# A change to a kernel

A Trainium2 kernel in Tile. Each change is traced through the code before it is run; then its result is given, and at the end why.

## The inputs

The reference program's inputs, by name, type and shape:

~~~text
L0_attn_x: float32 [8, 1024, 512]
L0_attn_W1: float32 [512, 3072]
L0_attn_b1: float32 [3072]
L0_attn_W2: float32 [1024, 512]
L0_attn_b2: float32 [512]
L0_attn_init_h: float32 [1024]
L0_ffn_gate_w: float32 [512, 32]
L0_ffn_shared_gate_w: float32 [512, 1024]
L0_ffn_shared_up_w: float32 [512, 1024]
L0_ffn_shared_down_w: float32 [1024, 512]
L0_ffn_routed_gate_w: float32 [32, 512, 1024]
L0_ffn_routed_up_w: float32 [32, 512, 1024]
L0_ffn_routed_down_w: float32 [32, 1024, 512]
~~~

## The kernel

This version passes the check below. Parts that the changes do not touch are left out, as marked.

~~~python
from contextlib import ExitStack
import concourse.bass as bass
import concourse.tile as tile
from concourse import mybir
from concourse.masks import make_identity
from concourse._compat import with_exitstack
FP = mybir.dt.float32
I32 = mybir.dt.int32
AF = mybir.ActivationFunctionType
ALU = mybir.AluOpType
AX = mybir.AxisListType
ET = mybir.EngineType
DRAM = bass.MemoryType.DRAM
PSUM = bass.MemoryType.PSUM
P = 128
T = 512
NT = T // P
BL = 32
NA = P // BL
C = 384
CT = C // P
WIDTHS = (
# ... lines 23 to 25 left out
EPS = 1e-5
# ... lines 27 to 44 left out
):
    nc = tc.nc
    B, S, H = x.shape
    N = B * S
    DI = init_h.shape[0]
    E, _, I = rgate_w.shape
    KH = H // P
    NJ = DI // P
    NI = I // P
    NTILE = N // P
    NCHUNK = N // T
    CPS = S // T
    assert len(WIDTHS) == E and max(WIDTHS) <= C and list(WIDTHS) == sorted(WIDTHS, reverse=True)
    KOV = -(-(N - WIDTHS[-1]) // C)
    least = [sum(w + 1 for w in WIDTHS[E - m :]) for m in range(1, E + 1)]
    MAXOV = max(m + 1 + (N - n) // C for m, n in enumerate(least) if n <= N)
    NCOL = (E + MAXOV) * CT
    HA = H // NA
    xf = x.rearrange("b s h -> (b s) h")
    of = out.rearrange("b s h -> (b s) h")
    const = ctx.enter_context(tc.tile_pool(name="const", bufs=1))
    dram = ctx.enter_context(tc.tile_pool(name="dram", bufs=1, space=DRAM))
    xnd = dram.tile([N, H], FP, name="xnd")
    rec1 = dram.tile([N + 1, H], FP, name="rec1")
    rec2 = dram.tile([N + 1, 3 * H], FP, name="rec2")
    def work(name):
        return pools["work"].tile([P, 512], FP, tag="w", name=name)
    pools = {}
    ident = const.tile([P, P], FP, name="ident")
    make_identity(nc, ident)
    ones = const.tile([P, P], FP, name="ones")
    nc.vector.memset(ones, 1.0)
    upper = const.tile([P, P], FP, name="upper")
# ... lines 78 to 82 left out
    def iota(name, n, step, base, cm=0):
        tf = const.tile([P, n], FP, name=name)
        def fill():
            ti = const.tile([P, n], I32, name=name + "_i", tag="iota_i")
            nc.gpsimd.iota(ti, pattern=[[step, n]], base=base, channel_multiplier=cm)
            nc.vector.tensor_copy(tf, ti)
        later.append(fill)
        return tf
    NIO = max(NCOL, P)
# ... lines 92 to 95 left out
    wid = const.tile([P, E], FP, name="wid")
    def widths(first, last):
        for e in range(first, last):
            nc.vector.memset(wid[:, e : e + 1], float(WIDTHS[e]))
    tok = iota("tok", NTILE, P, 0, cm=1)
    mhalf = const.tile([P, NT], FP, name="mhalf")
    nc.vector.memset(mhalf, -0.5)
    gw = const.tile([P, KH, E], FP, name="gw")
    b2b = const.tile([P, H], FP, name="b2b")
    piece = const.tile([P, 1], FP, name="piece")
    carry = const.tile([P, NJ], FP, name="carry")
    rank = const.tile([P, NTILE], FP, name="rank")
    emax = const.tile([P, NTILE], FP, name="emax")
    ovexp = const.tile([P, MAXOV], I32, name="ovexp")
    nov = const.tile([P, 1], I32, name="nov")
    eid = const.tile([P, E], I32, name="eid")
    def expert(where):
        e = nc.values_load(
            where, engines=[ET.SP], min_val=0, max_val=E - 1,
            skip_runtime_bounds_check_because="the numbers of experts, or a count of them, clamped",
        )
        return [w[bass.ds(e, 1)].rearrange("o a b -> (o a) b") for w in (rgate_w, rup_w, rdown_w)]
    class Chunk:
        def __init__(self, alloc, alloc_w, name, cols, fours, width, w_src, whole=False, direct=True):
            self.whole = whole
            self.direct = direct
            self.alloc, self.alloc_w, self.name, self.w_src = alloc, alloc_w, name, w_src
            self.width, self.cols, self.fours = width, cols, fours
            self.wt, self.src = [], None
            self.tiles = [
                (t, min(P, width - t * P)) for t in range(-(-width // P))
            ]
        def weight(self, tag):
            q = "gud".index(tag)
            w = self.alloc_w([P, KH * I], f"{self.name}_w{tag}")
            w = w.rearrange("p (k f) -> p k f", k=(KH, KH, NI)[q])
            self.src = self.src or self.w_src()
            rows = "(k p) f -> p k f" if tag == "d" else "(p k) f -> p k f"
            nc.sync.dma_start(out=w, in_=self.src[q].rearrange(rows, p=P))
            self.wt.append(w)
        def weights(self):
            for tag in "gud":
                self.weight(tag)
# ... lines 139 to 156 left out
        def gather_rest(self):
            self.rest = []
            for t, n in self.tiles:
                r = self.alloc([P, 3 * H], "rest", f"{self.name}_rest{t}")
                nc.gpsimd.indirect_dma_start(
                    out=r[:n, :], out_offset=None, in_=rec2[:, :],
                    in_offset=bass.IndirectOffsetOnAxis(ap=self.cols(t)[:n, :], axis=0),
                )
                self.rest.append(r)
# ... lines 166 to 191 left out
            def down(j, h):
                for m in range(KH):
                    nc.tensor.matmul(
                        accs[m][:, :W], lhsT=wd[:, j, m * P : (m + 1) * P], rhs=h[:, :W],
                        start=(j == 0), stop=(j == NI - 1),
                    )
# ... lines 198 to 205 left out
                            start=(k == 0), stop=(k == KH - 1),
                        )
                sig = alloc([P, C], "sig", f"{name}_sig{j}")
                nc.scalar.activation(sig[:, :W], g[:, :W], AF.Sigmoid)
                h = alloc([P, C], "h", f"{name}_h{j}")
                nc.vector.tensor_tensor(sig[:, :W], sig[:, :W], g[:, :W], ALU.mult)
                nc.vector.tensor_tensor(h[:, :W], sig[:, :W], u[:, :W], ALU.mult)
                if last is not None:
                    down(*last)
                last = (j, h)
                for step in between.get(j, ()):
                    step()
            down(*last)
            if self.direct:
                self.yT = alloc([P, KH, C], "yT", f"{name}_yT")
                for m in range(KH):
                    if m % 2:
                        nc.vector.tensor_copy(self.yT[:, m, :W], accs[m][:, :W])
                    else:
                        nc.scalar.copy(self.yT[:, m, :W], accs[m][:, :W])
                return
            nb = -(-W // BL)
            self.yT = alloc([P, C // BL, KH, BL], "yT", f"{name}_yT")
            for m in range(KH):
                nc.vector.transpose(
                    self.yT[:, :nb, m, :],
                    accs[m][:, : nb * BL].rearrange("p (b c) -> p b c", c=BL),
                )
        def store(self):
            nb = -(-self.width // BL)
            self.y = ydram[next(yturn) % len(ydram)]
            rows = self.y.rearrange("(b c) (a d) -> a c b d", c=BL, a=NA)
            for a in range(NA):
                nc.sync.dma_start(
                    out=rows[a, :, :nb, :],
                    in_=self.yT[a * BL : (a + 1) * BL, :nb].rearrange("p b m r -> p b (m r)"),
                )
        def fetch(self):
            rows, self.y = self.y, []
            for t, n in self.tiles:
                y = self.alloc([P, H], "y", f"{self.name}_y{t}")
                nc.sync.dma_start(out=y[:n, :], in_=rows[t * P : t * P + n, :])
                self.y.append(y)
        def sums(self, t):
            if t >= len(self.tiles):
                return
            n = self.tiles[t][1]
            name, alloc, r = self.name, self.alloc, self.rest[t]
            z = r[:n, 2 * H :]
            if self.direct:
                y = work(f"{name}_tb{t}")
                for m in range(KH):
                    nc.tensor.transpose(
                        y[:n, m * P : (m + 1) * P], self.yT[:, m, t * P : t * P + n], ident
                    )
                nc.vector.tensor_tensor(z, y[:n, :], z, ALU.add)
            else:
                zv = z.rearrange("p (m a r) -> p m a r", a=NA, r=BL)
                y = self.y[t][:n, :].rearrange("p (a m r) -> p m a r", a=NA, r=BL)
                nc.vector.tensor_tensor(zv, y, zv, ALU.add)
            sg = alloc([P, H], "s", f"{name}_s{t}")
            nc.scalar.activation(sg[:n, :], z, AF.Sigmoid)
            self.gate = getattr(self, "gate", {})
            self.gate[t] = z, sg
        def bias(self, t):
            if t < len(self.tiles):
                n, r = self.tiles[t][1], self.rest[t]
                nc.vector.tensor_tensor(r[:n, H : 2 * H], r[:n, H : 2 * H], b2b[:n, :], ALU.add)
        def finish(self, t):
            if t >= len(self.tiles):
                return
            n, col, r = self.tiles[t][1], self.cols(t), self.rest[t]
            z, sg = self.gate[t]
            nc.vector.tensor_tensor(z, z, sg[:n, :], ALU.mult)
            nc.vector.tensor_tensor(z, z, r[:n, H : 2 * H], ALU.mult)
            nc.vector.tensor_tensor(z, z, r[:n, :H], ALU.add)
            nc.gpsimd.indirect_dma_start(
                out=of[:, :], out_offset=bass.IndirectOffsetOnAxis(ap=col[:n, :], axis=0),
                in_=z, in_offset=None, bounds_check=N - 1, oob_is_err=False,
            )
    accs = []
    ydram = [dram.tile([C, H], FP, name=f"ydram{q}") for q in range(3)]
    yturn = iter(range(E))
    NW = 7
    turn = iter(range(3 * E))
    def alloc_w(shape, name):
        i = next(turn) % NW
        return pools["wa" if i < 4 else "wb"].tile(shape, FP, tag=f"w{i}", name=name)
    def alloc2(shape, tag, name):
        bufs = {"xs": 2 * CT, "xsT": 2, "sig": 2, "h": 3, "y": 3, "s": 2, "yT": 2, "rest": CT + 2}
        pool = pools["in" if tag in ("xs", "xsT") else "by"]
        return pool.tile(shape, FP, tag=tag, name=name, bufs=bufs[tag])
    chunks = [
        Chunk(
            alloc2, alloc_w, f"e{e}",
            lambda t, e=e: pools["idx"][:, e * CT + t : e * CT + t + 1],
            lambda t, b, e=e: pools["fours"][:, b, e * CT + t : e * CT + t + 1],
            WIDTHS[e], lambda e=e: expert(eid[0:1, e : e + 1]), e == 0, e == E - 1,
        )
        for e in range(E)
    ]
    NP = DI // (2 * P)
    JOBS = [
        (int(pair), kind)
        for word in "0fih 1fih 0gu 2fih 1gu 3fih 2gu 3gu".split()
        for pair, kinds in [(word[0], word[1:])] for kind in kinds
    ]
    JC = len(JOBS)
    SC = 7 * JC
    NJOB = NCHUNK * JC
    HT = T // 2
    KQ = KH // 2
    cols = {
        "f": (W1, DI), "i": (W1, 2 * DI), "h": (W1, 0), "g": (sgate_w, 0), "u": (sup_w, 0),
    }
    sdram = [dram.tile([P, 4 * KQ * P], FP, name=f"sdram{q}") for q in range(JC)]
    c1 = ExitStack()
    hp = c1.enter_context(tc.tile_pool(name="hp", bufs=1))
    xp = c1.enter_context(tc.tile_pool(name="xp", bufs=5))
    op = c1.enter_context(tc.tile_pool(name="op", bufs=1))
    sm = c1.enter_context(tc.tile_pool(name="sm", bufs=2))
    one = c1.enter_context(tc.tile_pool(name="one", bufs=1))
    ps_u = c1.enter_context(tc.tile_pool(name="ps_u", bufs=1, space=PSUM))
    pools["work"] = c1.enter_context(tc.tile_pool(name="ps_p", bufs=1, space=PSUM))
    order = ExitStack()
    order.enter_context(tc.manual_schedule())
    cj = ExitStack()
    jp = cj.enter_context(tc.tile_pool(name="jp", bufs=2, side="right"))
    ps_b = cj.enter_context(tc.tile_pool(name="ps_b", bufs=3, space=PSUM, side="right"))
    ps_x = cj.enter_context(tc.tile_pool(name="ps_x", bufs=1, space=PSUM, side="right"))
    now = 0
    steps = {}
    def at(slot, what, *args):
        assert slot >= now
        steps.setdefault(slot, []).append(lambda: what(*args))
    xnTs = {}
    class Prep:
        def __init__(self, c):
            self.c = c
            self.xs = {}
        def load(self, t):
            i = self.c * NT + t
            x_t = xp.tile([P, H], FP, tag="x", name=f"x{i}")
            nc.sync.dma_start(out=x_t, in_=xf[i * P : (i + 1) * P, :])
            self.xs[t] = x_t
        def stats(self, t):
            i = self.c * NT + t
            if t == 0:
                self.mv = sm.tile([P, NT, 2], FP, tag="mv", name=f"mv{self.c}")
                self.rs = sm.tile([P, NT], FP, tag="rs", name=f"rs{self.c}")
            st = sm.tile([P, 6], FP, tag="st", name=f"st{i}")
            nc.vector.bn_stats(st, self.xs[t])
            nc.vector.bn_aggr(self.mv[:, t, :], st)
        def variance(self, t, n):
            nc.vector.tensor_scalar(
                self.rs[:, t : t + n], self.mv[:, t : t + n, 1], EPS, None, ALU.add
            )
        def spread(self, t, n):
            rs = self.rs[:, t : t + n]
            nc.gpsimd.tensor_tensor(rs, rs, mhalf[:, :n], ALU.pow)
        def keep(self):
            rows = slice(self.c * T, (self.c + 1) * T)
            nc.sync.dma_start(out=rec2[rows, :H], in_=xf[rows, :])
        def normal(self, t):
            nc.vector.tensor_scalar(
                self.xs[t], self.xs[t], self.mv[:, t, 0:1], self.rs[:, t : t + 1],
                ALU.subtract, ALU.mult,
            )
        def store(self, t):
            i = (self.c * NT + t) * P
            nc.sync.dma_start(out=xnd[i : i + P, :], in_=self.xs[t])
        def pieces(self, t):
            i = (self.c * NT + t) * P
            x = self.xs[t] = xp.tile([P, NA, H // NA], FP, tag="x", name=f"xq{self.c * NT + t}")
            rows = xnd[i : i + P, :].rearrange("(b c) (a d) -> a c b d", c=BL, a=NA)
            for a in range(NA):
                nc.sync.dma_start(out=x[a * BL : (a + 1) * BL, :, :], in_=rows[a])
        def turn(self, t):
            if t == 0:
                xnTs[self.c] = jp.tile([P, KH, T], FP, tag="xnT", name=f"xnT{self.c}")
            nc.vector.transpose(
                xnTs[self.c][:, :, t * P : (t + 1) * P].rearrange("p k (b c) -> p b k c", c=BL),
                self.xs[t].rearrange("p b (r k) -> p b k r", k=KH),
            )
        def again(self, t):
            i = (self.c * NT + t) * P
            self.xs[t] = xp.tile([P, H], FP, tag="x", name=f"xr{self.c * NT + t}")
            nc.sync.dma_start(out=self.xs[t], in_=xnd[i : i + P, :])
        def transpose(self, t):
            if t == 0:
                xnTs[self.c] = jp.tile([P, KH, T], FP, tag="xnT", name=f"xnT{self.c}")
            if t > 1:
                tp = work(f"tp{self.c * NT + t}")
            else:
                tp = ps_x.tile([P, 512], FP, tag=f"x{t}", name=f"tp{t}")
            for k in range(KH):
                nc.tensor.transpose(
                    tp[:, k * P : (k + 1) * P], self.xs[t].rearrange("p (q k) -> p k q", k=KH)[:, k, :], ident
                )
            nc.scalar.copy(
                xnTs[self.c][:, :, t * P : (t + 1) * P],
                tp.rearrange("p (k q) -> p k q", k=KH),
            )
        def router(self):
            lgp = work(f"lgp{self.c}")
            for k in range(KH):
                nc.tensor.matmul(
                    lgp[k * E : (k + 1) * E, :], lhsT=gw[:, k, :], rhs=xnTs[self.c][:, k, :],
                    start=True, stop=True, tile_position=(0, k * E),
                )
            self.lgT = xp.tile([P, T], FP, tag="x", name=f"lgT{self.c}")
            nc.scalar.copy(self.lgT, lgp)
        def logits(self):
            self.ps = work(f"lgt{self.c}")
            for t in range(NT):
                nc.tensor.transpose(
                    self.ps[:, t * P : (t + 1) * P], self.lgT[:, t * P : (t + 1) * P], ident
                )
        def choose(self):
            c = self.c
            lg = self.lgT[:, : NT * E].rearrange("p (t e) -> p t e", t=NT)
            nc.vector.tensor_reduce(
                lg, self.ps.rearrange("p (t k e) -> p t e k", t=NT, k=KH), AX.X, ALU.add
            )
            self.top = top = sm.tile([P, NT], FP, tag="top", name=f"top{c}")
            nc.vector.tensor_reduce(top, lg, AX.X, ALU.max)
            oh = sm.tile([P, NT, E], FP, tag="oh", name=f"oh{c}")
            nc.vector.tensor_tensor(
                oh, lg, top.unsqueeze(2).to_broadcast([P, NT, E]), ALU.is_equal
            )
            nc.vector.tensor_tensor(
                oh, oh, desc.unsqueeze(1).to_broadcast([P, NT, E]), ALU.mult
            )
            nc.vector.tensor_reduce(emax[:, c * NT : (c + 1) * NT], oh, AX.X, ALU.max)
        def score(self):
            self.sc = sm.tile([P, NT], FP, tag="sc", name=f"sc{self.c}")
            nc.scalar.activation(self.sc, self.top, AF.Sigmoid)
        def scale(self, t):
            i = self.c * NT + t
            xn = self.xs.pop(t)
            nc.vector.tensor_scalar(xn, xn, self.sc[:, t : t + 1], None, ALU.mult)
            at(now + 2, lambda: nc.sync.dma_start(out=rec1[i * P : (i + 1) * P, :], in_=xn))
        def plan(self, g):
            g += 50 if self.c == 1 else 0
            for t in range(NT):
                at(g + 2 + 2 * t, self.load, t)
                at(g + 16 + 2 * t, self.stats, t)
                at(g + 32 + 2 * t, self.normal, t)
                at(g + 35 + 2 * t, self.store, t)
                at(g + 43 + 2 * t, self.pieces, t)
                at(g + 50 + 2 * t, self.turn, t)
                at(g + 72 + 2 * t, self.again, t)
                at(g + 86 + t, self.scale, t)
            at(g + 12, self.keep)
            at(g + 24, self.variance, 0, NT)
            at(g + 28, self.spread, 0, NT)
            at(g + 66, self.router)
            at(g + 72, self.logits)
            at(g + 76, self.choose)
            at(g + 80, self.score)
    first = Prep(0)
    for t in range(NT):
        first.load(t)
    vrow = const.tile([4 * NJ, P], FP, name="vrow")
    nc.sync.dma_start(out=vrow[0 : 3 * NJ, :], in_=b1.rearrange("(c p) -> c p", p=P))
    nc.sync.dma_start(out=vrow[3 * NJ :, :], in_=init_h.rearrange("(c p) -> c p", p=P))
    natural = {}
    def load(n):
        p, kind = JOBS[n % JC]
        src, base = cols[kind]
        base += p * 2 * P
        w = natural[n] = jp.tile([P, KH, 2 * P], FP, tag="nat", name=f"nat{n}", bufs=4)
        nc.sync.dma_start(
            out=w, in_=src[:, base : base + 2 * P].rearrange("(p k) f -> p k f", p=P)
        )
    for n in range(3):
        load(n)
    nc.sync.dma_start(out=gw, in_=gate_w.rearrange("(p k) e -> p k e", p=P))
    def zero_rows():
        for a in range(NA):
            nc.vector.memset(piece[a * BL : (a + 1) * BL, :], float(a))
        nc.sync.dma_start(out=b2b, in_=b2.unsqueeze(0).to_broadcast([P, H]))
        zrow = op.tile([1, H], FP, tag="ea", name="zrow")
        nc.vector.memset(zrow, 0.0)
        nc.gpsimd.dma_start(out=rec1[N : N + 1, :], in_=zrow)
        for q in range(3):
            nc.gpsimd.dma_start(out=rec2[N : N + 1, q * H : (q + 1) * H], in_=zrow)
    at(30, zero_rows)
    at(4, later[0])
    for k, fill in enumerate(later[1:]):
        at(36 + 4 * k, fill)
    for k in range(4):
        at(60 + 3 * k, widths, k * E // 4, (k + 1) * E // 4)
    def blocks(n):
        w = natural[n]
        return [w[:, k : k + KQ, m : m + P] for m in (0, P) for k in (0, KQ)]
    sums = {}
    def sum_tile(n):
        sums[n] = jp.tile([P, 4, KQ, P], FP, tag="sums", name=f"sums{n}", bufs=3)
    def combine(n, q):
        if q == 0:
            sum_tile(n)
        s = sums[n]
        A11, A12, A21, A22 = blocks(n)
        if q == 0:
            nc.gpsimd.tensor_tensor(s[:, 0], A21, A22, ALU.add)
        elif q == 1:
            nc.vector.tensor_tensor(s[:, 1], s[:, 0], A11, ALU.subtract)
        elif q == 3:
            nc.gpsimd.tensor_tensor(s[:, 3], A12, s[:, 1], ALU.subtract)
        else:
            nc.vector.tensor_tensor(s[:, 2], A11, A21, ALU.subtract)
    def save(n):
        nc.sync.dma_start(
            out=sdram[n % JC][:, :], in_=sums[n].rearrange("p s k f -> p (s k f)")
        )
    def fetch(n):
        sum_tile(n)
        nc.sync.dma_start(
            out=sums[n].rearrange("p s k f -> p (s k f)"), in_=sdram[n % JC][:, :]
        )
    for n in range(NJOB):
        if n >= 3:
            at(7 * (n - 2) + 2, load, n)
        if n >= JC:
            at(7 * (n - 2) + 4, fetch, n)
        else:
            for q, s in ((0, 0), (2, 2), (1, 4), (3, 7)):
                at(7 * n + s, combine, n, q)
            at(7 * n + 10, save, n)
    tsum = {}
    def t_sum(c, q):
        b = xnTs[c]
        B11, B12, B21, B22 = (
            b[:, k : k + KQ, m : m + HT] for k in (0, KQ) for m in (0, HT)
        )
        o = jp.tile([P, KQ, HT], FP, tag=f"t{q}", name=f"t{q}_{c}", bufs=1)
        l, r = {
            1: lambda: (B12, B11), 2: lambda: (B22, tsum[c, 1]),
            3: lambda: (B22, B12), 4: lambda: (B21, tsum[c, 2]),
        }[q]()
        nc.vector.tensor_tensor(o, l, r, ALU.subtract)
        tsum[c, q] = o
    for c in range(1, NCHUNK):
        for q, s in ((1, -5), (2, -2), (3, 3), (4, 8)):
            at(SC * c + s, t_sum, c, q)
    outs, banks = {}, {}
    def out_of(n):
        c, q = divmod(n, JC)
        p, kind = JOBS[q]
        outs[n] = jp.tile([P, 2, T], FP, tag="out", name=f"{kind}{c}_{p}", bufs=7)
        return outs[n]
    def bias(n, block):
        p, kind = JOBS[n % JC]
        col = "hfi".index(kind) * NJ + 2 * p + block
        return vec[:, col : col + 1]
    def plain(n, s):
        kind = JOBS[n % JC][1]
        for m in (s, s + 1) if s == 6 else (s,):
            block, k = divmod(m, KH)
            if k == 0 and n:
                banks[n, block] = ps_b.tile([P, 512], FP, tag="b", name=f"b{block}_{n}")
            ps = banks[n, block]
            part = slice(0 if n else HT, T)
            nc.tensor.matmul(
                ps[:, part], lhsT=natural[n][:, k, block * P : (block + 1) * P],
                rhs=xnTs[0][:, k, part], start=(k == 0), stop=(k == KH - 1),
            )
            if k == KH - 1:
                o = outs[n] if block else out_of(n)
                if kind in "gu":
                    nc.scalar.copy(o[:, block, :], ps)
                else:
                    nc.scalar.activation(o[:, block, :], ps, AF.Identity, bias=bias(n, block))
    def first_half():
        for block in range(2):
            ps = banks[0, block] = ps_b.tile([P, 512], FP, tag="b", name=f"b{block}_0")
            for k in range(KH):
                nc.tensor.matmul(
                    ps[:, :HT], lhsT=natural[0][:, k, block * P : (block + 1) * P],
                    rhs=xnTs[0][:, k, :HT], start=(k == 0), stop=(k == KH - 1),
                )
    def multiply(name, n):
        c = n // JC
        kind = JOBS[n % JC][1]
        A11, A12, A21, A22 = blocks(n)
        S = sums.get(n)
        b = xnTs[c]
        def B(k, m):
            return b[:, k * KQ : (k + 1) * KQ, m * HT : (m + 1) * HT]
        lhs, rhs, bank = {
            "P1": lambda: (A11, B(0, 0), "b"),
            "P2": lambda: (A12, B(1, 0), "a"),
            "P3": lambda: (S[:, 3], B(1, 1), "c"),
            "P4": lambda: (A22, tsum[c, 4], "b"),
            "P5": lambda: (S[:, 0], tsum[c, 1], "c"),
            "P6": lambda: (S[:, 1], tsum[c, 2], "b"),
            "P7": lambda: (S[:, 2], tsum[c, 3], "b"),
        }[name]()
        new = name in ("P1", "P2", "P5")
        if new:
            if bank == "b":
                ps = ps_b.tile([P, 512], FP, tag="b", name=f"b{n}")
            else:
                ps = ps_x.tile([P, 512], FP, tag=f"x{(n + (bank == 'a')) % 2}", name=f"{bank}{n}")
            banks[n, bank] = ps
        ps = banks[n, bank][:, :HT]
        for k in range(KQ):
            nc.tensor.matmul(
                ps, lhsT=lhs[:, k, :], rhs=rhs[:, k, :],
                start=(new and k == 0), stop=(k == KQ - 1),
                skip_group_check=True,
            )
        def part(tag, bufs):
            o = jp.tile([P, HT], FP, tag=tag, name=f"{tag}{n}", bufs=bufs)
            outs[n, tag] = o
            return o
        def evict(o, block):
            if block is None or kind in "gu":
                nc.scalar.copy(o, ps)
            else:
                nc.scalar.activation(o, ps, AF.Identity, bias=bias(n, block))
        if name == "P1":
            out_of(n)
            evict(part("p1", 2), 0)
            return
        o = outs[n]
        def join(eng, out, *tags):
            l, r = (outs.pop((n, tag)) for tag in tags)
            at(now + 1, lambda: eng.tensor_tensor(out, l, r, ALU.add))
        if name == "P2":
            evict(part("a", 2), None)
            join(nc.vector, o[:, 0, :HT], "a", "p1")
        elif name == "P5":
            evict(part("p5", 2), None)
        elif name == "P6":
            evict(part("u2", 2), 0)
        elif name == "P3":
            evict(part("c", 2), None)
            join(nc.vector, o[:, 0, HT:], "c", "u2")
        elif name == "P7":
            evict(part("u3", 2), 1)
            join(nc.vector if c == NCHUNK - 1 else nc.gpsimd, o[:, 1, HT:], "u3", "p5")
        elif name == "P4":
            evict(o[:, 1, :HT], 1)
            natural.pop(n)
    ORDER = (("P1", 0), ("P4", 2), ("P5", 0), ("P7", 1), ("P2", 0), ("P6", 0), ("P3", 0))
    rnn_h, ffn_h = {}, {}
    class Cell:
        def __init__(self, c, p):
            self.c, self.p = c, p
        def tmp(self, tag):
            return jp.tile([P, 2, T], FP, tag=tag, name=f"{tag}{self.c}_{self.p}", bufs=1)
        def size(self, v, tag):
            n = JC * self.c + JOBS.index((self.p, "f"))
            self.f, self.i, self.h = (outs[n + q] for q in range(3))
            t = self.tmp(tag)
            setattr(self, "l" + v, t)
            nc.scalar.activation(t, getattr(self, v), AF.Abs)
        def exp(self, v):
            v = getattr(self, v)
            nc.scalar.activation(v, v, AF.Exp, scale=-1.0)
        def log(self, v):
            v = getattr(self, v)
            nc.scalar.activation(v, v, AF.Ln, bias=ones[:, 0:1])
        def difference(self):
            self.d = d = self.lf
            nc.vector.tensor_tensor(d, d, self.li, ALU.subtract)
        def less(self):
            d = self.d
            nc.vector.scalar_tensor_tensor(d, self.i, 0.0, d, ALU.min, ALU.add)
        def more(self):
            d = self.d
            nc.vector.scalar_tensor_tensor(d, self.f, 0.0, d, ALU.min, ALU.subtract)
        def gate(self, v, sign):
            nc.scalar.activation(getattr(self, v), self.d, AF.Sigmoid, scale=sign)
        def sigmoid(self):
            self.e = self.tmp("m")
            nc.scalar.activation(self.e, self.h, AF.Sigmoid)
        def positive(self):
            nc.scalar.activation(self.h, self.h, AF.Relu)
        def value(self):
            nc.vector.scalar_tensor_tensor(self.h, self.e, 0.5, self.h, ALU.min, ALU.add)
        def weighed(self):
            nc.vector.tensor_tensor(self.f, self.f, self.h, ALU.mult)
        def scan(self, s):
            c, p = self.c, self.p
            j = 2 * p + s
            if s == 0:
                rnn_h[c, p] = hp.tile([P, 2, T], FP, tag="r", name=f"h{c}_{p}", bufs=5)
# ... lines 696 to 703 left out
        def plan(self):
            g = SC * self.c + 7 * JOBS.index((self.p, "f"))
            for slot, what, *args in (
                (24, self.size, "f", "d"), (25, self.exp, "lf"), (26, self.size, "i", "m"),
                (28, self.exp, "li"), (29, self.log, "lf"), (31, self.log, "li"),
                (32, self.difference), (33, self.less), (34, self.more),
                (36, self.gate, "i", 1.0), (37, self.gate, "f", -1.0),
                (39, self.sigmoid), (40, self.positive),
                (42, self.value), (43, self.weighed), (45, self.scan, 0), (47, self.scan, 1),
            ):
                at(g + slot, what, *args)
    class Hidden:
        def __init__(self, c, p):
            self.c, self.p = c, p
            self.n = JC * c + JOBS.index((p, "g"))
        def sigmoid(self):
            self.sig = jp.tile([P, 2, T], FP, tag="m", name=f"ssig{self.c}_{self.p}", bufs=1)
            nc.scalar.activation(self.sig, outs[self.n], AF.Sigmoid)
        def silu(self):
            nc.vector.tensor_tensor(self.sig, self.sig, outs[self.n], ALU.mult)
        def up(self):
            h = hp.tile([P, 2, T], FP, tag="s", name=f"sh{self.c}_{self.p}", bufs=6)
            nc.vector.tensor_tensor(h, self.sig, outs[self.n + 1], ALU.mult)
            ffn_h[self.c, self.p] = h
        def plan(self):
            g = 7 * self.n
            at(g + 25, self.sigmoid)
            at(g + 28, self.silu)
            at(g + 30, self.up)
    for c in range(NCHUNK):
        if c + 1 < NCHUNK:
            Prep(c + 1).plan(SC * c)
        for p in range(NP):
            Cell(c, p).plan()
            Hidden(c, p).plan()
    HC = H // 2
    UNIT = ("P1", "P2", "P6", "P5", "P7", "P3", "P4")
    tdram = {}
    def out_block(half, k, m):
        w = (W2, sdown_w)[half].rearrange("(q k p) f -> p q k f", k=2, p=P)
        return w[:, :, k, m * HC : (m + 1) * HC]
    def out_tile(name):
        return op.tile([P, NP, HC], FP, tag="wo", name=name, bufs=3)
    out_blks = {}
    def out_load(half, k, m):
        tag, bufs = (("r", 5), ("s", 6))[half]
        w = hp.tile([P, NP, HC], FP, tag=tag, name=f"wo{half}_{k}{m}", bufs=bufs)
        nc.sync.dma_start(out=w, in_=out_block(half, k, m))
        out_blks.setdefault(half, []).append(w)
    def out_sum(half, q):
        B11, B12, B21, B22 = out_blks[half][:4]
        l, r = {
            1: lambda: (B12, B11), 3: lambda: (B22, B12),
            2: lambda: (B22, out_blks[half][4]), 4: lambda: (B21, out_blks[half][5]),
        }[q]()
        o = out_tile(f"ot{half}_{q}")
        nc.vector.tensor_tensor(o, l, r, ALU.subtract)
        if q in (1, 2):
            out_blks[half].append(o)
        d = tdram[half, q] = dram.tile([P, NP * HC], FP, name=f"tdram{half}_{q}")
        at(now + 3, lambda: nc.sync.dma_start(out=d[:, :], in_=o.rearrange("p q f -> p (q f)")))
    for half, (a, b) in enumerate(((6, 18), (14, 40))):
        for k in range(4):
# ... lines 767 to 773 left out
    def out_fetch():
# ... lines 775 to 778 left out
        if "far" in pools:
            turn = next(far_turn)
            if turn % 5 < 2:
                o = pools["far"].tile([P, NP, HC], FP, tag="far", name=f"far{turn}")
# ... lines 783 to 793 left out
    HALF = 2 * P
    def out_part(c, half, p):
        h = (rnn_h, ffn_h)[half][c, p]
        return [h[:, k, m * HALF : (m + 1) * HALF] for m in range(2) for k in range(2)]
    def out_combine(c, half, q, p):
        if p == 0:
            out_s[q] = op.tile([P, NP, HALF], FP, tag=f"s{q}", name=f"s{q}_{c}_{half}")
        A11, A12, A21, A22 = out_part(c, half, p)
        o = out_s[q][:, p, :]
        eng, l, r, op_ = {
            1: lambda: (nc.gpsimd, A21, A22, ALU.add),
            2: lambda: (nc.vector, out_s[1][:, p, :], A11, ALU.subtract),
            3: lambda: (nc.gpsimd, A11, A21, ALU.subtract),
            4: lambda: (nc.vector, A12, out_s[2][:, p, :], ALU.subtract),
        }[q]()
        eng.tensor_tensor(o, l, r, op_)
    for c in range(NCHUNK):
        g = SC * (c + 1)
        fast = c == NCHUNK - 1
        for p in range(NP):
            for q in range(1, 5):
                if p == NP - 1:
                    slot = (1, 2, 4, 6)[q - 1]
                else:
                    slot = (110, 112, 122, 132)[q - 1] + p - SC
                at(g + slot, out_combine, c, 0, q, p)
                if fast:
# ... lines 821 to 824 left out
    def out_store(c, half, m, o):
        i = (c * NT + 2 * m) * P
        rows = rec2[i : i + 2 * P, (half + 1) * H : (half + 2) * H]
        nc.sync.dma_start(out=rows.rearrange("(q p) f -> p q f", p=P), in_=o)
    def project_out():
        for n, u in enumerate(units):
            c, half = u
            chain, side = (
                ps_u.tile([P, 2, HC], FP, tag=f"u{(n + k) % 2}", name=f"u{k}_{n}")
                for k in range(2)
            )
            o = [op.tile([P, 2, H], FP, tag=f"o{m}", name=f"o{half}_{c}_{m}") for m in range(2)]
            part = {}
            def evict(name, ps):
                t = part[name] = op.tile([P, 2, HC], FP, tag="e" + name[0], name=f"{name}_{n}")
                nc.scalar.copy(t, ps)
            for name in UNIT:
                w = out_w.pop((u, name))
                ps = side if name in ("P2", "P5", "P3") else chain
                for q in range(2):
                    for p in range(NP):
# ... lines 846 to 855 left out
                        if q == 1 and p == NP - 1:
                            if name == "P1":
                                evict("a1", ps)
                            elif name == "P2":
                                nc.vector.tensor_tensor(o[0][:, :, :HC], ps, part["a1"], ALU.add)
                            elif name == "P6":
                                evict("a2", ps)
                            elif name == "P5":
                                evict("b5", ps)
                            elif name == "P7":
                                nc.scalar.copy(o[1][:, :, HC:], ps)
                                nc.gpsimd.tensor_tensor(
                                    o[1][:, :, HC:], o[1][:, :, HC:], part["b5"], ALU.add
                                )
                            elif name == "P3":
                                nc.vector.tensor_tensor(o[0][:, :, HC:], ps, part["a2"], ALU.add)
                                at(now + 2, out_store, c, half, 0, o[0])
                            else:
                                nc.scalar.copy(o[1][:, :, :HC], ps)
                                at(now + 2, out_store, c, half, 1, o[1])
                            out_fetch()
                        yield
    class Dispatch:
        G = 16
        def big(self, shape, name):
            return xp.tile(shape, FP, tag="x", name=name)
        def bc(self, ap, n):
            return ap.unsqueeze(2).to_broadcast([P, ap.shape[1], n])
        def rep(self, ap, n):
            return ap.unsqueeze(1).to_broadcast([P, n, ap.shape[1]])
        run = None
        oos = []
        def ranks(self, q):
            G = self.G
# ... lines 890 to 906 left out
            self.run = sm.tile([P, E], FP, name=f"run{q}", tag="run")
# ... lines 908 to 937 left out
        def places(self):
            one, ps = self.one, self.totals
            def col(name):
                return one.tile([E, 1], FP, name=name)
            def row(name, n=E):
                return one.tile([E, n], FP, name=name)
            def total(of, name):
                c = col(name)
                nc.vector.tensor_reduce(c, of, AX.X, ALU.add)
                return c
# ... lines 948 to 994 left out
            self.where = where = one.tile([P, E], FP, name="where")
# ... lines 996 to 1013 left out
        def slots(self):
            one, G = self.one, self.G
            where = one.tile([P, NTILE], FP, name="wheres")
# ... lines 1017 to 1026 left out
            def integer(name, src, *by):
                i = one.tile([P, NTILE], I32, name=name + "_i", tag="int", bufs=2)
                nc.vector.tensor_scalar(i, src, *by)
                f = one.tile([P, NTILE], FP, name=name, tag="as" + name)
                nc.vector.tensor_copy(f, i)
                return f
            both = one.tile([P, NTILE], I32, name="both")
# ... lines 1034 to 1049 left out
            slot = one.tile([P, NTILE], I32, name="slot")
# ... lines 1051 to 1055 left out
            self.cell = one.tile([P, NTILE], I32, name="cell")
            nc.vector.tensor_copy(self.cell, col)
            yield
        NTAB = 8
        def clear(self):
            self.tabs = [
                dram.tile([P * NCOL, 1], FP, name=f"tab{k}") for k in range(self.NTAB)
            ]
            empty = self.big([P, NCOL], "empty")
            nc.vector.memset(empty, float(N))
            for tab in self.tabs:
                nc.sync.dma_start(out=tab.rearrange("(p c) o -> p (c o)", p=P), in_=empty)
        def enter(self, i):
            nc.gpsimd.indirect_dma_start(
                out=self.tabs[i % self.NTAB][:, :],
                out_offset=bass.IndirectOffsetOnAxis(ap=self.cell[:, i : i + 1], axis=0),
                in_=tok[:, i : i + 1], in_offset=None,
            )
        def collect(self):
            n = self.NTAB // 2
            self.two = [self.big([P, 2, NCOL], f"two{k}") for k in range(n)]
            for k, tab in enumerate(self.tabs):
                nc.sync.dma_start(
                    out=self.two[k // 2][:, k % 2, :],
                    in_=tab.rearrange("(p c) o -> p (c o)", p=P),
                )
        def merge(self, which):
            two = self.two
            if which < 2:
                nc.vector.tensor_tensor(two[which], two[which], two[which + 2], ALU.min)
            elif which == 2:
                nc.vector.tensor_tensor(two[0], two[0], two[1], ALU.min)
            else:
                nc.vector.tensor_tensor(two[0][:, 0, :], two[0][:, 0, :], two[0][:, 1, :], ALU.min)
                nc.vector.tensor_copy(pools["idx"], self.two[0][:, 0, :])
                self.table = dram.tile([P, NCOL], FP, name="table")
                nc.sync.dma_start(out=self.table[:, :], in_=two[0][:, 0, :])
        def numbers(self, half):
            f = self.big([P, 2, NCOL], f"number{half}")
            rows = self.table.rearrange("(b c) q -> c b q", c=BL)[:, 2 * half : 2 * half + 2, :]
            for a in range(NA):
                nc.sync.dma_start(out=f[a * BL : (a + 1) * BL, :, :], in_=rows)
            at(now + 3, lambda: nc.vector.tensor_scalar(
                pools["fours"][:, 2 * half : 2 * half + 2, :], f, float(NA), piece[:, 0:1],
                ALU.mult, ALU.add,
            ))
    for t in range(NT):
        first.stats(t)
        first.variance(t, 1)
        first.spread(t, 1)
        if t:
            first.normal(t - 1)
            first.transpose(t - 1)
        if t == 2:
            first_half()
    first.normal(NT - 1)
    first.transpose(NT - 1)
    vps = work("vps")
    nc.tensor.transpose(vps[:, : 4 * NJ], vrow, ident[: 4 * NJ, : 4 * NJ])
    vec = const.tile([P, 4 * NJ], FP, name="vec")
    nc.vector.tensor_copy(vec, vps[:, : 4 * NJ])
    bias_h, bias_f, bias_i = (vec[:, g * NJ : (g + 1) * NJ] for g in range(3))
    h0 = vec[:, 3 * NJ :]
    ginit = const.tile([P, NJ], FP, name="ginit")
    ge = const.tile([P, NJ], FP, name="ge")
    nc.vector.tensor_scalar(ge, h0, 0.0, None, ALU.min)
    nc.scalar.activation(ge, ge, AF.Exp)
    nc.vector.tensor_scalar(ginit, ge, 1.0, None, ALU.add)
    nc.vector.reciprocal(ginit, ginit)
    nc.vector.tensor_tensor(ge, ge, ginit, ALU.mult)
    nc.vector.scalar_tensor_tensor(ginit, h0, 0.0, ge, ALU.max, ALU.add)
    at(8, first.keep)
    at(5, first.router)
    at(8, first.logits)
    at(11, first.choose)
    at(14, first.score)
    for t in range(NT):
        at(15 + t, first.scale, t)
    d = Dispatch()
    d.one = one
    GC = d.G // NT
    def spread_out(gen):
        if next(gen, gen) is not gen:
            at(now + 1, spread_out, gen)
    at(SC + 100, d.clear)
    for q in range(NCHUNK // GC - 1):
        at(SC * (GC * (q + 1) - 2) + 94, lambda q=q: spread_out(d.ranks(q)))
    last = SC * (NCHUNK - 1)
    def table():
        for part in (d.ranks(NCHUNK // GC - 1), d.places(), d.slots()):
            yield from part
        first = max(now + 3, last - 2)
        end = first + (11 * NTILE) // 5
        for i in range(NTILE):
            at(first + (11 * i) // 5, d.enter, i)
        at(end + 4, d.collect)
        for which in range(4):
            at(end + 13 + which, d.merge, which)
        at(max(end + 17, END + 1), chunks[0].gather_in)
        for half in range(2):
            at(max(end + 20, END + 4) + half, d.numbers, half)
    at(last - SC + 94, lambda: spread_out(table()))
    fill = project_out()
    PER = len(UNIT) * NP * 2
    END = SC * NCHUNK + 18
    RATE = 7 / 3
    filled = 0
    def due(slot):
        c, s = divmod(slot, SC)
        if c == 0:
            return 0
        s -= 1
        if c == NCHUNK:
            return int(2 * (c - 1) * PER + min(max(RATE * s, 0), 2 * PER))
        part = min(max(s / 62, 0), 1) + min(max((s - 62) / 74, 0), 1)
        return int((2 * (c - 1) + part) * PER)
    for k in range(3):
        at(SC - 12 + 2 * k, out_fetch)
    for now in range(END):
        name, back = ORDER[now % 7]
        n = now // 7 - back
        if now < SC:
            plain(now // 7, now % 7)
        elif JC <= n < NJOB:
            multiply(name, n)
        for step in steps.pop(now, ()):
            step()
        while filled < due(now):
            next(fill)
            filled += 1
    cj.close()
    ix = ctx.enter_context(tc.tile_pool(name="ix", bufs=1, side="right"))
    pools["idx"] = ix.tile([P, NCOL], I32, name="idx")
    pools["fours"] = ix.tile([P, NA, NCOL], I32, name="fours")
    c2 = ExitStack()
    pools["wa"] = c2.enter_context(
        tc.tile_pool(name="wa", bufs=1, side="right", reuse_waits="tile")
    )
    pools["in"] = c2.enter_context(
        tc.tile_pool(name="in2", bufs=2, side="right", reuse_waits="tile")
    )
    ps_w = ctx.enter_context(
        tc.tile_pool(name="ps_w", bufs=4, space=PSUM, side="right", reuse_waits="tile")
    )
    pools["far"] = c1.enter_context(tc.tile_pool(name="far", bufs=2, side="right"))
    for _ in range(2):
        out_fetch()
    chunks[0].weight("g")
    k = 0
    while filled < 2 * NCHUNK * PER:
        now += 1
        for step in steps.pop(now, ()):
            step()
        while filled < due(now):
            next(fill)
            filled += 1
        k += 1
        if k in (6, 26):
            chunks[0].weight("ud"[k // 26])
    next(fill, None)
    while steps:
        now += 1
        for step in steps.pop(now, ()):
            step()
    pools["work"] = ps_w
    for t in range(CT):
        chunks[0].transpose(t)
    c1.close()
    pools["acc"] = ctx.enter_context(
        tc.tile_pool(name="ps_acc", bufs=4, space=PSUM, reuse_waits="tile")
    )
    for m in range(KH):
        acc = pools["acc"].tile([P, H], FP, tag="acc", name=f"acc{m}")
        nc.vector.memset(acc, 0.0)
        accs.append(acc)
    with ExitStack() as c3:
        pools["wb"] = c3.enter_context(tc.tile_pool(name="wb", bufs=1, reuse_waits="tile"))
        pools["by"] = c3.enter_context(tc.tile_pool(name="by", bufs=2, reuse_waits="tile"))
        chunks[1].weights()
        chunks[1].gather_in()
        for e, chunk in enumerate(chunks):
            between = {j: [] for j in range(NI)}
            if e:
                before = chunks[e - 1]
                between[0].append(before.store)
                between[1].append(before.fetch)
                for t in range(CT):
                    between[1 + t].append(lambda t=t: before.bias(t))
                    between[3 + t].append(lambda t=t: before.sums(t))
                    between[4 + t].append(lambda t=t: before.finish(t))
            if e + 2 < E:
                between[1].append(lambda: chunks[e + 2].weight("g"))
                between[2].append(chunks[e + 2].gather_in)
            if e + 1 < E:
                for t in range(CT):
                    between[5 + t].append(lambda t=t: chunks[e + 1].transpose(t))
            between[6].append(chunk.gather_rest)
            if e + 2 < E:
                between[7] += [lambda q=q: chunks[e + 2].weight(q) for q in "ud"]
            if e == E - 1:
                for t in range(CT):
                    between[7].append(lambda t=t: chunk.bias(t))
            chunk.compute(between)
        for step in (chunks[-1].sums, chunks[-1].finish):
            for t in range(CT):
                step(t)
    order.close()
    c2.close()
    with tc.tile_pool(name="wo", bufs=3) as wo, tc.tile_pool(name="so", bufs=3) as so:
        n = nc.values_load(
            nov[0:1, 0:1], min_val=0, max_val=MAXOV,
            skip_runtime_bounds_check_because="a sum of at most MAXOV comparisons of counts that sum to N",
        )
        with tc.For_i(0, n, 1) as i:
            ci = so.tile([P, CT], I32, tag="ci", name="ci")
            nc.vector.tensor_copy(ci, pools["idx"][:, bass.ds(i * CT + E * CT, CT)])
            cf = so.tile([P, NA, CT], I32, tag="cf", name="cf")
            nc.vector.tensor_copy(cf, pools["fours"][:, :, bass.ds(i * CT + E * CT, CT)])
            def alloc(shape, tag, name):
                return so.tile(shape, FP, tag=tag, name=name)
            chunk = Chunk(
                alloc, lambda shape, name: wo.tile(shape, FP, tag="w", name=name), "ov",
                lambda t: ci[:, t : t + 1], lambda t, b: cf[:, b, t : t + 1], C,
                lambda: expert(ovexp[0:1, bass.ds(i, 1)]),
            )
            chunk.weights()
            chunk.gather_in()
            chunk.gather_rest()
            for t in range(CT):
                chunk.transpose(t)
            chunk.compute({})
            for t in range(CT):
                chunk.bias(t)
                chunk.sums(t)
                chunk.finish(t)
_INS = [
# ... lines 1292 to 1295 left out
_OUTS = [((8, 1024, 512), "float32")]
def kernel(**inputs):
# ... lines 1298 to 1304 left out
    for name in _INS:
        a = _np.ascontiguousarray(inputs[name])
        arrays[f"in_{name}_dram"] = a
        args.append(nc.dram_tensor(f"in_{name}_dram", a.shape, _mybir.dt.from_np(a.dtype), kind="ExternalInput").ap())
    for i, (shape, dtype) in enumerate(_OUTS):
        dt = _mybir.dt.from_np(_np.dtype(dtype))
        args.append(nc.dram_tensor(f"out_{i}_dram", shape, dt, kind="ExternalOutput").ap())
# ... lines 1312 to 1317 left out
~~~

## The check

Each version is built for the chip and then run in the instruction-level simulator with its race detector on. The run must end, and the outputs must be finite and agree with the reference within bounds. A version can fail by a data race, a semaphore race, a deadlock, NaN or inf, wrong values, a read of memory that it has not written, or a refusal by the build. The simulator fills memory that was never written with NaN and refuses most reads of bytes that still belong to an earlier tile. Tile gives a tile its slot at its first write; tiles of one tag take their slots in the order in which the code first writes them, while other ready work may be reordered; a deadlock over slots is found when the kernel is built. The race detector takes semaphore waits and drains, with what follows from them, as order. Queue order serves between TensorE's matmuls and transposes, except in the row-tile case below; on another engine it does not order a compute instruction's write after an earlier compute instruction's read, whatever the distance. It also counts as data races, when nothing orders them, two engines on one PSUM bank and 32-partition quadrant, reads included; two matmuls from different row tiles of one tiling mode into one bank and quadrant; and two Pool instructions in which different Q7 cores both read or both write the same 16 partitions, the cores being counted from each operand's start partition. A wait on an engine's compute instruction covers its earlier compute instructions. Most reads of SBUF or PSUM bytes last written under another tensor's name are refused, padding included.

## Change 1, to the kernel above

~~~diff
--- before.py
+++ after.py
@@ -313,6 +313,7 @@
     JC = len(JOBS)
     SC = 7 * JC
     NJOB = NCHUNK * JC
+    NPL = 3
     HT = T // 2
     KQ = KH // 2
     cols = {
@@ -530,9 +531,9 @@
         if n >= JC:
             at(7 * (n - 2) + 4, fetch, n)
         else:
-            for q, s in ((0, 0), (2, 2), (1, 4), (3, 7)):
-                at(7 * n + s, combine, n, q)
-            at(7 * n + 10, save, n)
+            for q, s in ((0, 1), (2, 3), (1, 5), (3, 8)):
+                at(7 * max(n - 1, 0) + s, combine, n, q)
+            at(7 * n + 4, save, n)
     tsum = {}
     def t_sum(c, q):
         b = xnTs[c]
@@ -546,6 +547,8 @@
         }[q]()
         nc.vector.tensor_tensor(o, l, r, ALU.subtract)
         tsum[c, q] = o
+    for q in range(1, 5):
+        at(5 + 3 * q, t_sum, 0, q)
     for c in range(1, NCHUNK):
         for q, s in ((1, -5), (2, -2), (3, 3), (4, 8)):
             at(SC * c + s, t_sum, c, q)
@@ -1174,9 +1177,9 @@
     for now in range(END):
         name, back = ORDER[now % 7]
         n = now // 7 - back
-        if now < SC:
+        if now < 7 * NPL:
             plain(now // 7, now % 7)
-        elif JC <= n < NJOB:
+        if NPL <= n < NJOB:
             multiply(name, n)
         for step in steps.pop(now, ()):
             step()
~~~

### Trace

1. The diff, hunk by hunk.
 - Hunk 1 adds the constant `NPL = 3`.
 - Hunk 2 moves the `combine` slots of the first `JC` jobs to `7 * max(n - 1, 0) + s` with s = 1, 3, 5, 8, and moves `save` from `7 * n + 10` to `7 * n + 4`. It touches tag "sums" (bufs=3), `natural` (tag "nat", bufs=4) and `sdram`.
 - Hunk 3 adds `t_sum` for chunk 0 at slots 8, 11, 14, 17. It touches tags t1 to t4 (bufs=1) and `xnTs[0]`.
 - Hunk 4 runs `plain` only for slots below 21 and `multiply` for every n from 3. It touches `ps_b`, `ps_x`, `outs`, and the tags p1, a, p5, u2, c, u3.

2. Sizes. The job string gives 3+3+2+3+2+3+2+2 = 20 entries, so JC = 20 and SC = 140. The output shape gives N = 8192, hence NCHUNK = 16 and NJOB = 320. With H = 512, KH = 4 and KQ = 2. A `sums` tile is [P, 4, 2, 128], and its four planes are written separately by q = 0, 1, 2, 3.

3. Hunk 2, a middle trip, n = 10. Combine q=0 falls at slot 64, q=2 at 66, q=1 at 68 and q=3 at 71. `save` falls at 74. All four planes are written before the DMA reads them. `load(10)` is at 7*8+2 = 58, before slot 64. For n = 19 the combines are at 127, 129, 131, 134 and the save at 137. Both trips are in order.

4. Hunk 2, the first trips. For n = 1, `max(0, 0)` is 0: combines at 1, 3, 5, 8, and save at 11. That is in order. For n = 0, `max(-1, 0)` is also 0: combines at 1, 3, 5, 8. Its save is at `7 * 0 + 4`, slot 4. Does something keep that save behind slot 8? `at` only appends a lambda to `steps[slot]`, and the loop runs `for step in steps.pop(now, ()): step()` in slot order. So the emitted order for job 0 is: plane 0 at slot 1, plane 2 at slot 3, `save(0)` at slot 4, plane 1 at slot 5, plane 3 at slot 8.

5. What `save(0)` reads. Its source is `sums[n].rearrange("p s k f -> p (s k f)")`, the whole tile: all four planes, 1024 fp32 values per partition. Planes 1 and 3 are written by
 `nc.vector.tensor_tensor(s[:, 1], s[:, 0], A11, ALU.subtract)` and
 `nc.gpsimd.tensor_tensor(s[:, 3], A12, s[:, 1], ALU.subtract)`,
 both traced after the DMA. Tile tracks dependencies in trace order, so it makes these writes wait for the DMA's read; it cannot turn them into producers of it. The fault therefore does not depend on timing, and it is not a race.

6. Could those bytes hold something valid? `sum_tile(0)` takes the first "sums" buffer. `jp` is opened on the right side, and no printed line opens another SBUF pool on that side before it; `ix`, `wa`, `in2` and `far` come after `cj.close()`. Within `jp`, "sums" has buffers of its own, and job 0 is the first user, at slot 1. Planes 1 and 3 have therefore never been written when slot 4 reads them, and they hold the simulator's NaN fill.

7. Does the bad data matter later? `fetch(20)` at 7*18+4 = 130 reads `sdram[0]` into `sums[20]`. `multiply("P6", 20)` uses `S[:, 1]` and P3 uses `S[:, 3]`. So NaN would enter the f job of pair 0 in chunk 1 and in every later chunk, because `save` runs once per job. The unwritten read at slot 4 comes well before that.

8. Hunk 3. `t_sum(0, q)` runs at 8, 11, 14, 17. `xnTs[0]` is fully written by the `first.transpose` calls traced before the loop. tsum 2 reads tsum 1 and tsum 4 reads tsum 2, both earlier. The first reader is P5 of n = 3 at slot 23. With one buffer per tag, `t_sum(1, 1)` at slot 135 is traced after the last reader of t1: P5 of n = 19 is at 19*7+2 = 135, and `multiply` runs ahead of the steps in a slot. For t2, P6 of n = 19 is at 138 and `t_sum(1, 2)` is at 138, again after it. For t3, P7 of 19 is at 143, which is also the slot of `t_sum(1, 3)`. For t4, P4 of 19 is at 148, the same slot as `t_sum(1, 4)`. Each reader precedes its overwrite.

9. Hunk 4, the handover. Slots 0 to 20 run `plain` for n = 0, 1, 2; `multiply` is skipped there, since now//7 - back stays below 3. At slot 21 P1 runs with n = 3; at slot 22 P4 would have n = 1 and is skipped; at slot 24 P7 would have n = 2 and is skipped. No `multiply` step finds a missing `banks[n, "b"]`, since P1 of each n precedes its P6, P7 and P4. `S` for n = 3 exists from slot 15, and its plane 3 is written at 22, before P3 at 27. Bank "b" gets `start=True` only from P1, and P6, P7 and P4 each read it after accumulating into it.

10. Hunk 4, buffers and consumers. P4 of n pops `natural` at 7n+15, and `load(n + 4)` at 7n+16 follows it. `sums[n]` is last read by P7 at 7n+10, and n+3 is first written at 7n+15. In `Cell`, with g = 7n for the f job, `size("f")` at g+24 follows P4 of f at g+15; `size("i")` at g+26 follows P4 of i at g+22; `sigmoid` of h at g+39 follows P4 of h at g+29. `Hidden.up` at 7n+30 follows P4 of n+1 at 7n+22. The bias column source `vec` is filled before the loop. The new chunk-0 operands are SBUF inputs for the Pool and Vector operations, and in `multiply` PSUM is read only by ScalarE, so the Trainium skill's rule that GPSIMD cannot touch PSUM is kept.

11. Weighing. Hunks 3 and 4 hold up in the printed lines. In hunk 2 job 0 alone breaks: `max` clamps its combines to slot 0 while its `save` moved one job earlier without the same clamp. `save(0)` at slot 4 copies two planes that first get values at slots 5 and 8. This is certain on every schedule and is met near the start of the run. The forecast is a failure by a read of never-written memory; if the simulator let that copy through, NaN would follow from chunk 1 on.

Verdict before the run: it reads memory that it has not written, or goes out of bounds (chance of passing: 3 in 100).

### Result

The version read memory that it had not written, or went out of bounds.

~~~text
RuntimeError: Attempt to read data for sbuf tensor sums0_237 (id: 43) accessed memory that's partially uninitialized
~~~

## Trying a fix

Steps 4 to 6 found this fault: `sums0_237` is the tile named `sums0` of job 0, and "partially uninitialized" fits planes 1 and 3 at slot 4. The suffix 237 and id 43 are generated labels. The save needs the clamp of the combines.

~~~diff
--- before.py
+++ after.py
@@ -534,5 +534,5 @@
             for q, s in ((0, 1), (2, 3), (1, 5), (3, 8)):
                 at(7 * max(n - 1, 0) + s, combine, n, q)
-            at(7 * n + 4, save, n)
+            at(7 * max(n - 1, 0) + 11, save, n)
     tsum = {}
     def t_sum(c, q):
~~~

Job 0 now saves at slot 11, after its last combine at 8; every other job keeps slot `7 * n + 4`. The first buffer of "sums" is wanted again only at slot 15, by job 3, so three buffers still serve and no space is added. The first fault could hide one in the early use of `multiply`, but its sums, banks and outputs recount in order, which leaves mainly the left-out lines as risk. Chance of passing: 88 in 100.

The patched version passed the check.

The run confirms that the clamped save cures the fault in the simulator; the patched version was not run on a chip. The patch puts the save three slots after job 0's last combine, as for every other job, and keeps the change apart from job 0's early store, now one slot later than in the first kernel. Starting job 0's combines earlier would be another place to mend. Hunks 3 and 4 passed only together with the repaired hunk 2, so neither is proven alone.

## Why change 1 failed

The message bears out the rule of step 5: a DMA reads what was written before it in trace order, and a later write can only wait for it.

Before the change neither of the two formulas had a clamp. The combines of every job stood at `7 * n` plus 0, 2, 4 and 7 and its save at `7 * n + 10`, so the store came last for job 0 too.

A chip would be harmed (not run). Stale planes would go to `sdram[0]`, and `fetch` of jobs 20, 40 and so on would hand them to P6 and P3.

The trace in hindsight. The forecast was right, for the real cause. Step 4 decided it by running n = 0 through both lines; steps 5 and 6 followed it to the unwritten bytes.

One claim is false in part. Step 10 says of the sums buffer that "n+3 is first written at 7n+15". That holds only while n+3 is below 20; fetched jobs are first written by `fetch` at 7n+11. This is still after the P7 read at 7n+10, so the conclusion stands.

Step 11 says that the save of job 0 "moved one job earlier"; it moved six slots, from 10 to 4, and a job has seven, which changes nothing in the verdict. The patched version, which keeps hunks 3 and 4 as they were, bears out the conclusion of steps 8 to 10 for this check. Step 6 looked for earlier right-side pools in the printed lines only; the message confirms that the bytes were unwritten.

To carry over. When the writes of a tile and its reads are placed by separate slot formulas, compute the slots of the first and last jobs in both, above all where one formula has a clamp, and check that each read follows the last write of the bytes it needs.
